# A change to a kernel

A Trainium2 kernel in raw Bass. Each change is traced through the code before it is run; then its result is given, and at the end why.

## The inputs

From the reference program:

~~~python
kernel_name = 'mk_xattn_ffn_d2_seqx_r4_5bd88a'
~~~

The reference program's inputs, by name, type and shape:

~~~text
x: float32 [4, 1024, 256]
ctx_768: float32 [4, 64, 192]
L0_xattn_w_q: float32 [256, 1024]
L0_xattn_w_kv: float32 [192, 2048]
L0_xattn_w_out: float32 [1024, 256]
L0_xattn_b_out: float32 [256]
L0_ffn_w_gate: float32 [768, 256]
L0_ffn_w_up: float32 [768, 256]
L0_ffn_w_down: float32 [256, 768]
L1_xattn_Wq: float32 [256, 1024]
L1_xattn_Wk: float32 [192, 1024]
L1_xattn_Wv: float32 [192, 1024]
L1_xattn_Wo: float32 [1024, 256]
L1_xattn_bo: float32 [256]
L1_xattn_q_down: float32 [256, 32]
L1_xattn_q_up: float32 [32, 1024]
L1_xattn_q_alpha: float32 [1]
L1_xattn_k_down: float32 [192, 32]
L1_xattn_k_up: float32 [32, 1024]
L1_xattn_k_alpha: float32 [1]
L1_xattn_v_down: float32 [192, 32]
L1_xattn_v_up: float32 [32, 1024]
L1_xattn_v_alpha: float32 [1]
L1_xattn_o_down: float32 [1024, 32]
L1_xattn_o_up: float32 [32, 256]
L1_xattn_o_alpha: float32 [1]
L1_xattn_Wk_ipa: float32 [192, 1024]
L1_xattn_Wv_ipa: float32 [192, 1024]
L1_ffn_Wr: float32 [256, 8]
L1_ffn_br: float32 [8]
L1_ffn_W1: float32 [8, 256, 1024]
L1_ffn_b1: float32 [8, 1024]
L1_ffn_W2: float32 [8, 1024, 256]
L1_ffn_b2: float32 [8, 256]
~~~

## The kernel

This version passes the check below. Parts that the changes do not touch are left out, as marked.

~~~python
from contextlib import ExitStack
import concourse.bass as bass
from concourse import mybir
F32 = mybir.dt.float32
I16 = mybir.dt.int16
I32 = mybir.dt.int32
U16 = mybir.dt.uint16
U32 = mybir.dt.uint32
F16 = mybir.dt.float16
ALU = mybir.AluOpType
ACT = mybir.ActivationFunctionType
AX = mybir.AxisListType
RMAX = bass.bass_isa.ReduceOp.max
P = 128
B, S, D = 4, 1024, 256
T = B * S
NT = T // P
# ... lines 18 to 61 left out
def need(eng, sem, n):
    if not (isinstance(n, int) and n <= 0):
# ... lines 64 to 72 left out
def there(t, n):
    return not isinstance(t, int) or 0 <= t < n
# ... lines 75 to 422 left out
    fold["odown"] = place(NP * RANK).rearrange("p (t r) -> p t r", t=NP)
    fold["alpha"] = place(2)
    fold["oup"] = place(D, RANK)
    fold["up"] = place(INNER, RANK)
    order += [(fold["down"], w["q_down"].rearrange("(t p) r -> p t r", p=P), taken[0])]
    for n, key in enumerate(("q_alpha", "o_alpha")):
        order += [(fold["alpha"][:, n:n + 1], w[key].unsqueeze(0).to_broadcast([P, 1]), taken[0])]
    order += [(fold["odown"], w["o_down"].rearrange("(t p) r -> p t r", p=P), taken[0]), (fold["oup"], w["o_up"], taken[0]),
              (fold["up"], w["q_up"], taken[0])]
    taken[0] = NP * B * P + 8 * INNER + 2 * INNER
    fold["WqT"] = place(NP * D).rearrange("p (j d) -> p j d", j=NP)
    fold["in_order"], fold["loads"] = order, len(order)
    fold["in"], fold["clear"] = a.sem("fold_in"), a.sem("fold_clear")
    return fold
def rstd_of(nc, tag, stats, mv, rstd, nmr=None):
    with Scope(nc, tag) as s:
        ve, sd = s.sb("ve", [P, NT]), s.sb("sd", [P, NT])
        m, a, b, c = s.sem("m"), s.sem("a"), s.sem("b"), s.sem("c")
        block = s.block()
        @block.vector
        def _(dve):
            for t in range(NT):
                last = nc.vector.bn_aggr(mv[:, t, :], stats[:, t, :])
            last.then_inc(m, 1)
            dve.wait_ge(m, 1)
            nc.vector.tensor_scalar(ve[:, :], mv[:, :, 1], EPS, None, ALU.add).then_inc(a, 1)
            dve.wait_ge(b, 1)
            nc.vector.reciprocal(rstd[:, :], sd[:, :]).then_inc(c, 1)
            if nmr is not None:
                dve.wait_ge(c, 1)
                nc.vector.scalar_tensor_tensor(out=nmr[:, :], in0=mv[:, :, 0], scalar=-1.0, in1=rstd[:, :],
                                               op0=ALU.mult, op1=ALU.mult)
        @block.scalar
        def _(act):
            act.wait_ge(a, 1)
            nc.scalar.activation(sd[:, :], ve[:, :], ACT.Sqrt).then_inc(b, 1)
def in_steps_by(eng, n, lead, lag, u, step):
    for k in range(-lead, u):
        step(k, k % u)
    with eng.Fori(1, n // u - 1, 1) as i:
        for j in range(u):
            step(u * i + j, j)
    for k in range(n - u, n + lag):
        step(k, k % u)
def attention(nc, tag, groups, bias_in, x_res, mv, rstd, nmr, stats, ident, M, VW, unscale, experts_w=None, ssq=None, w1=None, totals=None,
              quant=None, used=(), ahead=None):
    assert NT == 4 * E
    NG = len(groups)
    NS = 4
    with Scope(nc, tag) as s:
        xn = s.sb("xn", [P, 2, D])
        xnT_hi, xnT_lo = ([s.sb(f"xnT_{n}{j}", [P, DT, P], F16) for j in range(2)] for n in ("hi", "lo"))
        sc = [s.sb(f"sc{j}", [P, H, KV]) for j in range(NS)]
        mx = s.sb("mx", [P, NS, H, NG])
        sm = s.sb("sm", [P, NS, H, NG])
        ri = s.sb("ri", [P, NS, H, NG])
        pT_hi, pT_lo = ([s.sb(f"pT_{n}{j}", [P, NP, P], F16) for j in range(2)] for n in ("hi", "lo"))
        bias = s.sb("bias", [P, D])
        ps_xT = s.ps("ps_xT", [P, CH])
        ps_s = [s.ps(f"ps_s{j}", [P, INNER]) for j in range(2)]
        ps_p = s.ps("ps_p", [P, NP, P])
        ps_y = s.ps("ps_y", [P, CH])
        names = ("bias_s", "xn_r", "xb_r", "xT_r", "xhi_r", "xlo_r", "sc_r", "ev_r", "mx_r", "sub_r", "exp_r", "sum_r",
                 "ri_r", "prob_r", "pT_r", "phi_r", "plo_r", "y_r", "res_r")
        (bias_s, xn_r, xb_r, xT_r, xhi_r, xlo_r, sc_r, ev_r, mx_r, sub_r, exp_r, sum_r,
         ri_r, prob_r, pT_r, phi_r, plo_r, y_r, res_r) = (s.sem(n) for n in names)
        if experts_w:
            half = [s.sb(f"half{j}", [P, WN // 2]) for j in range(3)]
            half_in = [s.sem(f"half_in{j}") for j in range(3)]
            ones, bm, scale1 = s.sb("ones", [P, P]), s.sb("bm", [P, 1]), s.sb("scale1", [P, 1])
            ones_r, ssq_r, arrived, bm_r, total_r, chain, scale_r, whi_r, wlo_r = (
                s.sem(n) for n in ("ones_r", "ssq_r", "arrived", "bm_r", "total_r", "chain", "scale_r", "whi_r", "wlo_r"))
        if quant:
            NB = FF * D // (P * QB)
            qw = quant["w"]
            bam, bsc, brs = (s.sb(n, [P, 3, NB]) for n in ("bam", "bsc", "brs"))
            top, gtop = s.sb("top", [P, 3]), s.sb("gtop", [P, 3])
            loaded = [s.sem(f"loaded{i}") for i in range(3)]
            top_r, gtop_r, fin = (s.sem(n) for n in ("top_r", "gtop_r", "fin"))
            stage = [s.sem(f"stage{j}") for j in range(2)]
# ... lines 503 to 510 stand in the diff
        def _(sp):
            sp.dma_start(bias[:, :], bias_in.unsqueeze(0).to_broadcast([P, D])).then_inc(bias_s, 16)
            if quant:
                for i, src in enumerate(quant["src"]):
                    sp.dma_start(qw[i].rearrange("p (o b) q -> p o (b q)", o=src.shape[0] // P),
                                 src.rearrange("(o p) i -> p o i", p=P)).then_inc(loaded[i], 16)
            def load_half(m, e, h):
                src = experts_w[m]
                rows = src.shape[1] // 2
                b = 2 if m else h
                sp.dma_start(half[b][:, :].rearrange("p (t n) -> p t n", n=src.shape[2]),
                             src[bass.ds(e, 1), h * rows:(h + 1) * rows, :].rearrange("o (t p) n -> p (o t) n", p=P)
                             ).then_inc(half_in[b], 16)
            if experts_w:
                load_half(1, 0, 0)
                load_half(0, 0, 0)
                load_half(0, 0, 1)
                sp.wait_ge(ssq_r, 1)
                load_half(1, 0, 1)
                for dst, src in ahead["loads"]:
                    sp.dma_start(dst, src).then_inc(ahead["in"], 16)
                for sem in used:
                    sp.sem_clear(sem)
                for e in range(1, E):
                    sp.wait_ge(ssq_r, 4 * e)
                    load_half(1, e, 0)
                    for h in range(2):
                        sp.wait_ge(wlo_r, 2 * e + h - 1)
                        load_half(0, e, h)
                    sp.wait_ge(ssq_r, 4 * e + 1)
                    load_half(1, e, 1)
                    sp.wait_ge(res_r, 4 * e)
                    ahead["copy"](sp, e - 1)
        @block.tensor
        def _(pe):
            def column_sums(e):
                need(pe, xhi_r, NS * e + 7 if not isinstance(e, int) else min(NS * e + 7, NT))
                need(pe, xlo_r, NS * e + 7 if not isinstance(e, int) else min(NS * e + 7, NT))
                pe.wait_ge(bm_r, e + 1)
                nc.tensor.matmul(ps_xT[:, D:D + 1], ones[:, :], bm[:, :], start=True, stop=True).then_inc(total_r, 1)
            def turn_x(t, j):
                pe.wait_ge(xn_r, t + 1)
                need(pe, xhi_r, t)
                need(pe, xlo_r, t)
                for d in range(DT):
                    last = nc.tensor.transpose(ps_xT[:, d * P:(d + 1) * P], xn[:, j, d * P:(d + 1) * P], ident[:, :])
                last.then_inc(xT_r, 1)
            def scores(t, j):
                pe.wait_ge(xhi_r, t + 1)
                pe.wait_ge(xlo_r, t + 1)
                need(pe, ev_r, t - 1)
                off = t // (NT // B) * INNER
                m = [x[:, :, :, :].rearrange("p d b n -> p d (b n)") for x in M]
                parts = [(xnT_hi[j], m[0]), (xnT_hi[j], m[1]), (xnT_lo[j], m[0])]
                for c in range(2):
                    for n, (d, (a, b)) in enumerate((d, p) for d in range(DT) for p in parts):
                        last = nc.tensor.matmul(ps_s[j][:, c * CH:(c + 1) * CH], a[:, d, :],
                                                b[:, d, bass.ds(off + c * CH, CH)],
                                                start=(n == 0), stop=(n == 3 * DT - 1))
                last.then_inc(sc_r, 1)
            def turn_probs(t, j):
                pe.wait_ge(prob_r, t + 1)
                for g in range(2):
                    need(pe, phi_r, 2 * (t - 1) + g + 1)
                    need(pe, plo_r, 2 * (t - 1) + g + 1)
                    for n in range(4 * g, 4 * g + 4):
                        last = nc.tensor.transpose(ps_p[:, n, :], sc[j][:, 2 * n:2 * n + 2, :], ident[:, :])
                    last.then_inc(pT_r, 1)
            def output(t, j):
                pe.wait_ge(phi_r, 2 * t + 2)
                pe.wait_ge(plo_r, 2 * t + 2)
                need(pe, res_r, t)
                off = t // (NT // B) * (NP * D)
                v = [x[:, :, :, :].rearrange("p b j n -> p (b j n)") for x in VW]
                for n in range(NP):
                    for i, (a, b) in enumerate(((pT_hi, v[0]), (pT_hi, v[1]), (pT_lo, v[0]))):
                        last = nc.tensor.matmul(ps_y[:, 0:D], a[j][:, n, :], b[:, bass.ds(off + n * D, D)],
# ... lines 588 to 601 stand in the diff
                    output(k - 1, (j + 1) % 2)
            if experts_w:
                pe.wait_ge(ones_r, 1)
            in_steps_by(nc.tensor, NT, 4, 1, NS, step)
        @block.scalar
        def _(act):
            def norm(t, j):
                need(act, xT_r, t - 1)
                nc.scalar.activation(xn[:, j, :], tile(x_res, t), ACT.Identity, bias=nmr[:, bass.ds(t, 1)],
                                     scale=rstd[:, bass.ds(t, 1)]).then_inc(xn_r, 1)
            def high_x(t, j):
                act.wait_ge(xT_r, t + 1)
                need(act, sc_r, t - 1)
                nc.scalar.mul(xnT_hi[j][:, :, :], turned(ps_xT), XN_SCALE).then_inc(xhi_r, 1)
            def take_scores(t, j):
                act.wait_ge(sc_r, t + 1)
                need(act, pT_r, 2 * (t - 3))
                nc.scalar.copy(sc[j][:, :, :], ps_s[j % 2][:, :].rearrange("p (h k) -> p h k", h=H)).then_inc(ev_r, 1)
            def high_p(t, j):
                need(act, y_r, t - 1)
                for g in range(2):
                    act.wait_ge(pT_r, 2 * t + g + 1)
                    nc.scalar.mul(pT_hi[j][:, 4 * g:4 * g + 4, :], ps_p[:, 4 * g:4 * g + 4, :], P_SCALE).then_inc(phi_r, 1)
            def exps(t, j):
                act.wait_ge(sub_r, t + 1)
                nc.scalar.activation(sc[j][:, :, :], sc[j][:, :, :], ACT.Exp, scale=unscale[:, 0:1]).then_inc(exp_r, 1)
            def squares(e, m, h):
                part = half[2] if m else half[h]
                if m:
                    act.wait_ge(half_in[2], 16 * (2 * e + h + 1))
                else:
                    act.wait_ge(half_in[h], 16 * (e + 1))
                act.sem_inc(arrived, 1)
                out = part[:, :] if m else w1[0][:, bass.ds(e, 1), h * (WN // 2):(h + 1) * (WN // 2)].rearrange("p a n -> p (a n)")
                nc.scalar.activation(out, part[:, :], ACT.Square, accum_out=ssq[:, bass.ds(2 * m * E + 2 * e + h, 1)]
                                     ).then_inc(ssq_r, 1)
            def high_w(e, h):
                act.wait_ge(scale_r, e + 1)
                nc.scalar.activation(w1[0][:, bass.ds(e, 1), h * (WN // 2):(h + 1) * (WN // 2)].rearrange("p a n -> p (a n)"),
                                     half[h][:, :], ACT.Copy, scale=scale1[:, 0:1]).then_inc(whi_r, 1)
            def weights(e, j):
                if j == 0:
                    squares(e, 1, 0)
                elif j == 1:
                    squares(e, 0, 0)
                    squares(e, 0, 1)
                elif j == 2:
                    squares(e, 1, 1)
                else:
                    high_w(e, 0)
                    high_w(e, 1)
# ... lines 653 to 664 stand in the diff
                    exps(k + 2, (j + 2) % NS)
                if experts_w and there(k, NT):
                    weights(k // NS, j)
            if experts_w:
                act.sem_inc(whi_r, 1)
            in_steps_by(nc.scalar, NT, 4, 0, NS, step)
        @block.vector
        def _(dve):
            def maxima(t, j):
                dve.wait_ge(ev_r, t + 1)
                for g, (lo, hi) in enumerate(groups):
                    last = nc.vector.tensor_reduce(mx[:, j, :, g], sc[j][:, :, lo:hi], AX.X, ALU.max)
                last.then_inc(mx_r, 1)
            def rest_x(t, j):
                dve.wait_ge(xhi_r, t + 1)
                nc.vector.scalar_tensor_tensor(out=xnT_lo[j][:, :, :], in0=turned(ps_xT), scalar=XN_SCALE,
                                               in1=xnT_hi[j][:, :, :], op0=ALU.mult, op1=ALU.subtract).then_inc(xlo_r, 1)
            def rest_p(t, j):
                for g in range(2):
                    dve.wait_ge(phi_r, 2 * t + g + 1)
                    nc.vector.scalar_tensor_tensor(out=pT_lo[j][:, 4 * g:4 * g + 4, :], in0=ps_p[:, 4 * g:4 * g + 4, :],
                                                   scalar=P_SCALE, in1=pT_hi[j][:, 4 * g:4 * g + 4, :],
                                                   op0=ALU.mult, op1=ALU.subtract).then_inc(plo_r, 1)
            def sums(t, j):
                dve.wait_ge(exp_r, t + 1)
                for g, (lo, hi) in enumerate(groups):
                    last = nc.vector.tensor_reduce(sm[:, j, :, g], sc[j][:, :, lo:hi], AX.X, ALU.add)
                last.then_inc(sum_r, 1)
            def inverses(t, j):
                dve.wait_ge(sum_r, t + 1)
                nc.vector.reciprocal(ri[:, j, :, :], sm[:, j, :, :]).then_inc(ri_r, 1)
            def residual(t):
                dve.wait_ge(y_r, t + 1)
                dve.wait_ge(xb_r, t + 1)
                nc.vector.scalar_tensor_tensor(out=tile(x_res, t), in0=ps_y[:, 0:D], scalar=unscale[:, 1:2],
                                               in1=tile(x_res, t), op0=ALU.mult, op1=ALU.add).then_inc(res_r, 1)
            def statistics(t):
                dve.wait_ge(res_r, t + 1)
                nc.vector.bn_stats(tile(stats, t), tile(x_res, t))
            def scale_of(e):
                dve.wait_ge(ssq_r, 4 * e + 3)
                nc.vector.tensor_tensor(bm[:, :], ssq[:, bass.ds(2 * e, 1)], ssq[:, bass.ds(2 * e + 1, 1)],
                                        ALU.add).then_inc(bm_r, 1)
            def total(e):
                if there(NS * e + 7, NT):
                    dve.wait_ge(xhi_r, NS * e + 8)
                dve.wait_ge(total_r, e + 1)
                nc.vector.tensor_scalar(totals[:, bass.ds(e, 1)], ps_xT[:, D:D + 1], 1e-30, None, ALU.max).then_inc(chain, 1)
            def scale_a(e):
                dve.wait_ge(whi_r, 2 * e + 1)
                dve.wait_ge(chain, 3 * e + 1)
                nc.vector.tensor_scalar(scale1[:, :].bitcast(I32), totals[:, bass.ds(e, 1)].bitcast(I32), 24, 23,
                                        ALU.logical_shift_right, ALU.logical_shift_left).then_inc(chain, 1)
            def scale_b(e):
                dve.wait_ge(chain, 3 * e + 2)
                nc.vector.reciprocal(scale1[:, :], scale1[:, :]).then_inc(chain, 1)
            def scale_c(e):
                dve.wait_ge(chain, 3 * e + 3)
                nc.vector.tensor_scalar(scale1[:, :], scale1[:, :], 2.0 ** (14 - 64), None, ALU.mult).then_inc(scale_r, 1)
            def low_w(g, h):
                e = g - 1
                dve.wait_ge(whi_r, 2 * g + h)
                part = [w[:, bass.ds(e, 1), h * (WN // 2):(h + 1) * (WN // 2)].rearrange("p a n -> p (a n)") for w in w1]
                nc.vector.scalar_tensor_tensor(out=part[1], in0=half[h][:, :], scalar=scale1[:, 0:1], in1=part[0],
                                               op0=ALU.mult, op1=ALU.subtract).then_inc(wlo_r, 1)
            def levels(i, part):
                half = slice(part % 2 * NB // 2, (part % 2 + 1) * NB // 2)
                wi, am, sc, rs = qw[i][:, half, :], bam[:, i, half], bsc[:, i, half], brs[:, i, half]
                per = [P, NB // 2, QB]
                if part < 2:
                    dve.wait_ge(loaded[i], 16)
                    nc.vector.tensor_reduce(am, wi, AX.X, ALU.max, apply_absolute_value=True).then_inc(stage[part], 1)
                elif part < 4:
                    dve.wait_ge(stage[part % 2], 6 * i + 1)
                    if part == 3:
                        nc.vector.tensor_reduce(top[:, i:i + 1], bam[:, i, :], AX.X, ALU.max).then_inc(top_r, 1)
                    nc.vector.tensor_scalar(sc, am, 1.0 / 7.0, 1e-12, ALU.mult, ALU.max).then_inc(stage[part % 2], 1)
                    dve.wait_ge(stage[part % 2], 6 * i + 2)
                    nc.vector.reciprocal(rs, sc).then_inc(stage[part % 2], 1)
                    dve.wait_ge(stage[part % 2], 6 * i + 3)
                    nc.vector.tensor_tensor(wi, wi, rs.unsqueeze(2).to_broadcast(per), ALU.mult).then_inc(stage[part % 2], 1)
                elif part < 6:
                    dve.wait_ge(stage[part % 2], 6 * i + 4)
                    nc.vector.tensor_scalar(wi, wi, MAGIC, MAGIC, ALU.add, ALU.subtract).then_inc(stage[part % 2], 1)
                    dve.wait_ge(stage[part % 2], 6 * i + 5)
                    nc.vector.tensor_scalar(wi, wi, 7.0, -8.0, ALU.min, ALU.max).then_inc(stage[part % 2], 1)
                else:
                    dve.wait_ge(stage[part % 2], 6 * i + 6)
                    nc.vector.tensor_tensor(wi, wi, sc.unsqueeze(2).to_broadcast(per), ALU.mult)
            def powers():
                un, up = quant["un"], quant["up"]
                dve.wait_ge(gtop_r, 1)
                nc.vector.tensor_scalar(gtop[:, :], gtop[:, :], 1e-20, None, ALU.max).then_inc(fin, 1)
                dve.wait_ge(fin, 1)
                nc.vector.tensor_scalar(gtop[:, :].bitcast(I32), gtop[:, :].bitcast(I32), EXPONENT, None,
                                        ALU.bitwise_and).then_inc(fin, 1)
                dve.wait_ge(fin, 2)
                nc.vector.tensor_scalar(un[:, :], gtop[:, :], 2.0 ** -14, None, ALU.mult)
                nc.vector.reciprocal(up[:, :], gtop[:, :]).then_inc(fin, 1)
# ... lines 764 to 770 stand in the diff
                if experts_w and j == 0 and there(k - NS, NT):
                    low_w(k // NS, 0)
                    low_w(k // NS, 1)
                if experts_w and j == 2 and there(k, NT):
                    scale_of(k // NS)
                if there(k + 1, NT):
                    sums(k + 1, (j + 1) % NS)
                if there(k - 2, NT):
                    statistics(k - 2)
                if there(k + 1, NT):
                    inverses(k + 1, (j + 1) % NS)
                if quant and 3 <= k < 27:
                    levels((k - 3) // 8, (k - 3) % 8)
                if there(k + 3, NT):
# ... lines 785 to 792 stand in the diff
                if there(k, NT):
                    rest_p(k, j % 2)
                if experts_w and j == 3 and there(k, NT):
                    scale_c(k // NS)
            if quant:
                for k in range(-4, NT + 2):
                    step(k, k % NS)
                powers()
            else:
                in_steps_by(nc.vector, NT, 4, 2, NS, step)
        @block.gpsimd
        def _(pool):
            def against(t, j, what, op, sem):
                for g, (lo, hi) in enumerate(groups):
                    part = sc[j][:, :, lo:hi]
                    last = nc.gpsimd.tensor_tensor(part, part, what[:, j, :, g].unsqueeze(2).to_broadcast([P, H, hi - lo]), op)
                last.then_inc(sem, 1)
            def subtract(t, j):
                pool.wait_ge(mx_r, t + 1)
                against(t, j, mx, ALU.subtract, sub_r)
            def normalise(t, j):
                pool.wait_ge(ri_r, t + 1)
                against(t, j, ri, ALU.mult, prob_r)
            def add_bias(t):
                pool.wait_ge(xn_r, t + 1)
                nc.gpsimd.tensor_tensor(tile(x_res, t), tile(x_res, t), bias[:, :], ALU.add).then_inc(xb_r, 1)
            def step(k, j):
                if there(k + 1, NT):
                    normalise(k + 1, (j + 1) % NS)
                if there(k + 3, NT):
                    subtract(k + 3, (j + 3) % NS)
                if there(k + 4, NT):
                    add_bias(k + 4)
            if experts_w:
                nc.gpsimd.memset(ones[:, :], 1.0).then_inc(ones_r, 1)
            pool.wait_ge(bias_s, 16)
            in_steps_by(nc.gpsimd, NT, 4, 0, NS, step)
            if quant:
                pool.wait_ge(top_r, 3)
                nc.gpsimd.partition_all_reduce(gtop[:, :], top[:, :], P, RMAX).then_inc(gtop_r, 1)
def quantise_input(nc, x_res, stats, mv, rstd, nmr, scale_x, inv, xT, ident, w, up, WgT, WuT, WdT):
    TC = CH // P
    NM = 9
    with Scope(nc, "qx") as s:
        xn = [s.sb(f"xn{j}", [P, TC, D]) for j in range(2)]
        am, top, gm = s.sb("am", [P, NC]), s.sb("top", [P, 1]), s.sb("gm", [P, 1])
        ve, sd = s.sb("ve", [P, NT]), s.sb("sd", [P, NT])
        ps = [s.ps(f"ps{j}", [P, DT, CH]) for j in range(2)]
        ring = s.ps("ring", [P, 4, CH])
        c, xn_r, am_r, top_r, gm_r, t_r, e_r, made, high_r, moved, aggr_r, ve_r, sd_r, rs_r, nmr_r = (
            s.sem(n) for n in ("c", "xn_r", "am_r", "top_r", "gm_r", "t_r", "e_r", "made", "high_r", "moved",
                               "aggr_r", "ve_r", "sd_r", "rs_r", "nmr_r"))
        block = s.block()
        def parts(m):
            i, g = divmod(m, 3)
            if i < 2:
                return i, [x[:, :, 2 * g * P:(2 * g + 2) * P] for x in (WgT, WuT)[i]]
            return i, [x[:, 2 * g:2 * g + 2, :] for x in WdT]
        def banked(m):
            return ring[:, m % 4, :].rearrange("p (d n) -> p d n", d=2)
        @block.scalar
        def _(act):
            def high(m):
                i, (hi, lo) = parts(m)
                act.wait_ge(made, m + 1)
                nc.scalar.activation(hi, banked(m), ACT.Copy, scale=up[:, i:i + 1]).then_inc(high_r, 1)
            def norm(g):
                need(act, t_r, g - 1)
                need(act, am_r, g - 1)
                for i in range(TC):
                    t = TC * g + i
                    last = nc.scalar.activation(xn[g % 2][:, i, :], x_res[:, t, :], ACT.Identity,
                                                bias=nmr[:, t:t + 1], scale=rstd[:, t:t + 1])
                last.then_inc(xn_r, 1)
            high(0)
            high(1)
            act.wait_ge(ve_r, 1)
            nc.scalar.activation(sd[:, :], ve[:, :], ACT.Sqrt).then_inc(sd_r, 1)
            high(2)
            act.wait_ge(nmr_r, 1)
# ... lines 873 to 879 left out
        def _(pe):
# ... lines 881 to 892 left out
            def turn_x(g):
                pe.wait_ge(xn_r, g + 1)
                need(pe, e_r, g - 1)
                for d in range(DT):
                    for i in range(TC):
                        last = nc.tensor.transpose(ps[g % 2][:, d, i * P:(i + 1) * P],
                                                   xn[g % 2][:, i, d * P:(d + 1) * P], ident[:, :])
                last.then_inc(t_r, 1)
            for m in range(4):
                turn_w(m)
            for g in range(NC):
                turn_x(g)
# ... lines 905 to 950 left out
def gated_mlp(nc, x_res, stats, scale_x, inv, xT, xq, WgT, WuT, WdT, un, up_dram, gate, fold, l1, ctxT, room, used):
# ... lines 952 to 954 left out
    with Scope(nc, "gm") as s:
# ... lines 956 to 983 left out
        ps = s.ps("bank", [P, FT, CH])
# ... lines 985 to 990 left out
        with Scope(nc, "gu") as z:
# ... lines 992 to 1029 left out
            def _(act):
                def high_x(n):
                    act.wait_ge(lv_r, n + 1)
                    nc.scalar.copy(chunk(xq[0], n), lv[n % 2]).then_inc(xhi_r, 1)
# ... lines 1034 to 1054 left out
                high_x(0)
                high_x(1)
                act.wait_ge(cg_r, 1)
                for k in range(NC):
                    for h in range(2):
                        gate_out(2 * k + h)
                    if k + 2 < NC:
                        high_x(k + 2)
# ... lines 1063 to 1072 left out
            def _(dve):
# ... lines 1074 to 1076 left out
                def rest_x(n):
                    dve.wait_ge(xhi_r, n + 1)
                    nc.vector.tensor_tensor(chunk(xq[1], n), lv[n % 2], chunk(xq[0], n),
                                            ALU.subtract).then_inc(xlo_r, 1)
# ... lines 1081 to 1087 left out
                rest_x(0)
                whole(2)
                rest_x(1)
                for k in range(NC):
                    if k + 3 < NC:
                        whole(k + 3)
                    if k + 2 < NC:
                        rest_x(k + 2)
# ... lines 1096 to 1343 left out
    NS = 4
# ... lines 1345 to 1637 left out
def experts(nc, b2, b1T, eid, x_res, w1, w2, unscale, ident, xs, acc, table):
    Q = TR // P
    with Scope(nc, "ex") as s:
# ... lines 1641 to 1671 left out
        def _(sp):
# ... lines 1673 to 1678 left out
            def step(k, j):
                if there(k + 3, NTL):
# ... lines 1681 to 1685 left out
        def _(pe):
            def turn_x(i, j):
                pe.wait_ge(row_in[j], 16 * (i // 2 + 1))
                need(pe, xlo_r, i)
                for d in range(DT):
                    for q in range(Q):
                        last = nc.tensor.transpose(ps_t[:, d, q * P:(q + 1) * P], row[j][:, q, d * P:(d + 1) * P], ident[:, :])
                last.then_inc(t_r, 1)
# ... lines 1694 to 1720 left out
            def step(k, j):
                if there(k + 2, NTL):
                    turn_x(k + 2, j)
                if there(k + 1, NTL):
                    up(k + 1, (j + 1) % 2)
                if there(k, NTL):
# ... lines 1727 to 1729 left out
        def _(act):
            def high_x(i, j):
                act.wait_ge(t_r, i + 1)
                need(act, h_mm, 2 * (i - 1))
                nc.scalar.mul(xT_hi[j][:, :, :], ps_t[:, :, :], XN_SCALE).then_inc(xhi_r, 1)
# ... lines 1735 to 1744 left out
            def step(k, j):
                if there(k + 2, NTL):
                    high_x(k + 2, j)
                if there(k + 1, NTL):
# ... lines 1749 to 1751 left out
        def _(dve):
# ... lines 1753 to 1766 left out
            def rest_x(i, j):
                dve.wait_ge(xhi_r, i + 1)
                nc.vector.scalar_tensor_tensor(out=xT_lo[j][:, :, :], in0=ps_t[:, :, :], scalar=XN_SCALE,
                                               in1=xT_hi[j][:, :, :], op0=ALU.mult, op1=ALU.subtract).then_inc(xlo_r, 1)
# ... lines 1771 to 1779 left out
            def weigh(i, j):
                e = look_up(nc.vector, 1, i, E - 1)
                if isinstance(i, int) and i == 0:
# ... lines 1783 to 1792 left out
            def step(k, j):
                if there(k + 2, NTL):
                    rest_x(k + 2, j)
                if there(k - 1, NTL):
                    weigh(k - 1, (j + 1) % 2)
                if there(k, NTL):
                    keep_meta(k, j)
                if there(k + 1, NTL):
# ... lines 1801 to 1918 left out
~~~

## The check

Each version is built for the chip and then run in the instruction-level simulator with its race detector on. The run must end, and the outputs must be finite and agree with the reference within bounds. A version can fail by a data race, a semaphore race, a deadlock, NaN or inf, wrong values, a read of memory that it has not written, or a refusal by the build. The simulator fills memory that was never written with NaN and refuses most reads of bytes that still belong to an earlier tile.

## Change 1, to the kernel above

~~~diff
--- before.py
+++ after.py
@@ -503,8 +503,6 @@
         block = s.block()
         def tile(buf, t):
             return buf[:, bass.ds(t, 1), :].rearrange("p o d -> p (o d)")
-        def opening(k):
-            return isinstance(k, int) and k < 0
         def turned(ps):
             return ps[:, 0:D].rearrange("p (d n) -> p d n", d=DT)
         @block.sync
@@ -588,14 +586,12 @@
                                                 start=(n == 0 and i == 0), stop=(n == NP - 1 and i == 2))
                 last.then_inc(y_r, 1)
             def step(k, j):
-                if opening(k):
+                if there(k + 4, NT):
                     turn_x(k + 4, j % 2)
                 if there(k + 3, NT):
                     scores(k + 3, (j + 3) % 2)
                 if experts_w and j == 3 and there(k, NT):
                     column_sums(k // NS)
-                if there(k + 4, NT) and not opening(k):
-                    turn_x(k + 4, j % 2)
                 if there(k, NT):
                     turn_probs(k, j)
                 if there(k - 1, NT):
@@ -653,12 +649,10 @@
             def step(k, j):
                 if there(k + 4, NT):
                     norm(k + 4, j % 2)
-                if opening(k):
+                if there(k + 4, NT):
                     high_x(k + 4, j % 2)
                 if there(k + 3, NT):
                     take_scores(k + 3, (j + 3) % NS)
-                if there(k + 4, NT) and not opening(k):
-                    high_x(k + 4, j % 2)
                 if there(k, NT):
                     high_p(k, j % 2)
                 if there(k + 2, NT):
@@ -764,7 +758,7 @@
                 dve.wait_ge(fin, 3)
                 nc.vector.tensor_scalar(up[:, :], up[:, :], 2.0 ** 14, None, ALU.mult)
             def step(k, j):
-                if opening(k):
+                if there(k + 4, NT):
                     rest_x(k + 4, j % 2)
                 if there(k - 2, NT):
                     residual(k - 2)
@@ -785,8 +779,6 @@
                     maxima(k + 3, (j + 3) % NS)
                 if experts_w and j == 3 and there(k, NT):
                     total(k // NS)
-                if there(k + 4, NT) and not opening(k):
-                    rest_x(k + 4, j % 2)
                 if experts_w and j == 3 and there(k, NT):
                     scale_a(k // NS)
                     scale_b(k // NS)
~~~

### Trace

1. Hunks, in the diff's order.
   - 503: removes helper `opening(k)`.
   - 588 (PE): `turn_x(k + 4)` now comes first in every step, before `scores(k + 3)` and `column_sums`. It touches `ps_xT[:, 0:256]` and `xT_r`, and waits on `xn_r`, `xhi_r` and `xlo_r`.
   - 653 (ACT): `high_x(k + 4)` precedes `take_scores(k + 3)` in every step. It reads `ps_xT`, writes `xnT_hi`, and increments `xhi_r`.
   - 764 (DVE): `rest_x(k + 4)` comes first in every step. It reads `ps_xT`, writes `xnT_lo`, and increments `xlo_r`.
   - 785 (DVE): the late `rest_x` between `total` and `scale_a` is gone.

2. Name and bounds. The printed body of `attention` has no remaining use of `opening`. The guards `there(k + 4, NT)` keep t within 0..31, because NT = 32 and k = 28..31 gives t = 32..35, which is rejected. For k < 0 the order is the same as before. The first changed step is k = 0.

3. Could the new order deadlock in an ordinary step k?
   - PE `turn_x(k+4)` waits for `xn_r` k+5, from ACT `norm(k+4)` at the head of ACT step k. It also needs `xhi_r` and `xlo_r` at k+4, from step k-1.
   - ACT `high_x(k+4)` waits for `xT_r` k+5, from the head of PE step k, and needs `sc_r` k+3, from `scores(k+2)` in PE step k-1.
   - DVE `rest_x(k+4)` waits for `xhi_r` k+5, from ACT step k. `residual(k-2)` waits for `y_r` k-1, from `output(k-2)` in PE step k-1.
   - PE step k-1 must finish first. Its `turn_probs(k-1)` waits for `prob_r` k, from pool step k-2. Its `output(k-2)` needs `res_r` k-2, from `residual(k-3)` in DVE step k-1, which now follows `rest_x(k+3)`. That waits for `xhi_r` k+4 from the head of ACT step k-1, whose transpose is at the head of PE step k-1, before `output`. No cycle forms.

4. Could it deadlock in the weight step, k = 3, e = 0? `column_sums(0)` waits for `bm_r` 1, from `scale_of(0)` in DVE step 2. `total(0)` waits for `xhi_r` 8, from `high_x(7)` in ACT step 3, which precedes `high_w`, and for `total_r` 1. `scale_a` waits for `whi_r` 1, which `act.sem_inc(whi_r, 1)` supplies. `high_w` waits for `scale_r` 1, from `scale_c` after `rest_p(3)`. `rest_p(3)` needs `high_p(3)`, earlier in ACT step 3. All of this makes progress.

5. Are SBUF buffers overwritten early? `high_x(t)` writes `xnT_hi[t%2]`, last read by `scores(t-2)`. `need(act, sc_r, t - 1)` covers tiles through t-2. `rest_x(t)` writes `xnT_lo[t%2]` after `xhi_r` t+1, so it inherits that order. `norm(t)` writes `xn[t%2]` after `xT_r` t-1, so tile t-2 has been transposed. These are closed by those waits.

6. The `ps_xT` bank is shared by four parties: the transposes (columns 0..255), their two readers, `column_sums`, which writes column 256 (`ps_xT[:, D:D + 1]`), and `total`, which reads column 256. The tile is [P, CH] fp32. `CH` is defined in omitted lines, but `scores` writes CH columns in one matmul, so CH ≤ 512 and the tile occupies at most 2 KiB. Columns 0..255 and 256 are then within one bank if the tile starts on one. The Trainium skill states that a TensorE write and a ScalarE or VectorE access to one bank and quadrant at the same time is a collision even at disjoint columns. The question is what separates `column_sums` from the readers.

7. Old order at k = 3: `column_sums(0)` waits for `xhi_r` 7 and `xlo_r` 7, so tiles 0..6 have been read by both engines. Tile 7 had not been transposed. `turn_x(7)` followed on the same queue, so `high_x(7)` and `rest_x(7)`, gated by its `xT_r`, came after the sum matmul.

8. New order at k = 3:
   - PE: `turn_x(7)` increments `xT_r` to 8, then `scores(6)`, then `column_sums(0)`.
   - ACT: `high_x(7)` waits for `xT_r` 8 and `sc_r` 6 (from `scores(5)`), then reads `ps_xT`.
   - DVE: `rest_x(7)` reads `ps_xT` after `xhi_r` 8.
   - `column_sums(0)` still asks only for `xhi_r` 7 and `xlo_r` 7, both already required by `turn_x(7)`.

   Does another wait give the order? `scores(6)` waits for `xhi_r` 7, `xlo_r` 7 and `ev_r` 5. The last is `take_scores(4)`, from ACT step 1. `bm_r` 1 comes from `scale_of(0)` in DVE step 2, before `rest_x(7)` in DVE step 3. None includes `high_x(7)` or `rest_x(7)`. In the other direction, neither reader waits for `total_r` or for `sc_r` 7. The sum matmul is therefore unordered with both reads in the same bank.

9. Might time hide it? `scores(6)` runs 12 matmuls between the transpose and the sum, so ACT may usually finish first. That is no wait or completion edge, and a stalled ACT or DVE would overlap. The missing edge is what a race detector looks for.

10. Middle trip, k = 15, e = 3: `turn_x(19)` precedes `column_sums(3)`, which needs 19 on both counters while the tile-19 readers bring them to 20. The gap is the same. At k = 31, e = 7, the guard drops `turn_x(35)` and min gives 32, so all tiles are read and the last sum is safe. Seven of the eight sums are exposed, e = 0..6.

11. Does `turn_x(k+5)` race with `total(e)`, now that `xlo_r` k+5 arrives before `total`? `turn_x(8)` also waits for `xn_r` 9, from `norm(8)` in ACT step 4, queued behind `high_w(0)`. `high_w(0)` waits for `scale_r` 1, which follows `total(0)` through `chain`. This side is closed.

12. Values: `column_sums` with start=True clears written-bits but not data, so tile 7's transposed values remain. `total` reads column 256 only after `total_r`. Where timing is benign the numbers come out right, so wrong values are not the first expectation.

13. Weighing. Slots, waits and progress hold. The fault needs `experts_w`; the call is in omitted lines, but the printed branch exists for it. The forecast is a data race on the `ps_xT` bank: the `column_sums(0)` matmul against `high_x(7)` on ACT, and likewise `rest_x(7)` on DVE, first met at k = 3. The thresholds NS*e+7 were one tile short once the transpose moved ahead.

Verdict before the run: it fails with a data race (chance of passing: 4 in 100).

### Result

The version failed with a data race.

~~~text
PsumBankConflict: PSUM bank conflict (core 0): Activation READ(at1_ps_xT) and the earlier PE WRITE(at1_ps_xT) both use PSUM bank 0, partitions 0-31, and nothing orders them: the earlier instruction is PE instruction #3163 and engine Activation is only synchronized with PE instructions through #3150.
Prior Instruction I-5951 :  PE Matmult wait:S[at1_bm_r]>=1 out=[dt.float32@at1_ps_xT_set+256:[[512, 128], [1, 1]]] in=[dt.float32@at1_bm_set:[[1, 128], [1, 1]], dt.float32@at1_ones_set:[[128, 128], [1, 128]]] start_tensor_calc=True stop_tensor_calc=True tile_size=(128, 128) tile_position=(0, 0)  update:S[at1_total_r]++1
Current Instruction I-7060 : ACT Activation wait:S[at1_sc_r]>=6 out=[dt.float16@at1_xnT_hi1_set:[[256, 128], [1, 256]]] in=[dt.float32@at1_ps_xT_set:[[512, 128], [1, 256]], 0, 1024, 0] func=ActivationFunctionType.Identity  update:S[at1_xhi_r]++1
~~~

## Trying a fix

Step 8 found it: the write is `column_sums(0)`, waiting for `at1_bm_r` 1 (PE #3163); the read is `high_x(7)`, waiting for `at1_sc_r` 6. ACT knows PE only through #3150, 13 earlier: twelve `scores(6)` matmuls plus the sum put that at the last `turn_x(7)` transpose.

~~~diff
--- before.py
+++ after.py
@@ -543,6 +543,6 @@
         def _(pe):
             def column_sums(e):
-                need(pe, xhi_r, NS * e + 7 if not isinstance(e, int) else min(NS * e + 7, NT))
-                need(pe, xlo_r, NS * e + 7 if not isinstance(e, int) else min(NS * e + 7, NT))
+                need(pe, xhi_r, NS * e + 8 if not isinstance(e, int) else min(NS * e + 8, NT))
+                need(pe, xlo_r, NS * e + 8 if not isinstance(e, int) else min(NS * e + 8, NT))
                 pe.wait_ge(bm_r, e + 1)
                 nc.tensor.matmul(ps_xT[:, D:D + 1], ones[:, :], bm[:, :], start=True, stop=True).then_inc(total_r, 1)
~~~

Count 8 on both counters puts the reads of tile 7 before the first sum, and likewise for later sums; the last stays at 32. The new risk is deadlock, but `high_x(7)` and `rest_x(7)` need only `turn_x(7)`, `scores(5)` and earlier steps. `turn_x(8)` still follows `total(0)` through `scale_r` and `xn_r`. A hidden fault elsewhere is the remaining doubt. Chance of passing: 93 in 100.

The patched version passed the check.

The pass bears out the forecast: with `NS * e + 8` on both counters the check found no missing order, deadlock or other fault; the patched version was not run on a chip. The patch cures the fault and keeps the early `turn_x(k + 4)`. It gives up the overlap of the sum, and of the PE work behind it, with `high_x` and `rest_x` of tile 4e+7. The two changed lines were not tested apart. By the code the `xlo_r` line alone would order both readers, because `rest_x(t)` waits for `xhi_r` t+1 before it increments `xlo_r`.

## Why change 1 failed

The deciding rule, in the message and the Trainium skill's PSUM page, is that accesses are kept apart by bank and quadrant, not by column. Before the change the queue gave that order: the sum came ahead of the transpose whose `xT_r` released tile 7's readers. The page reports an error, and mostly wrong data for the reader, when a TensorE write meets a ScalarE or VectorE read. On a chip the run can end in that error with wrong data if the two accesses overlap; this version was not run on one.

The trace in hindsight. The forecast was right. Steps 7, 8 and 10 decided it and hold. The result bears out step 9: the 12 matmuls supply no ordering. The message names only the ACT pair; the DVE pair with `rest_x(7)` and the later sums are not reported. The patched version's two thresholds cover both readers and every sum. Step 6 inferred the size of `ps_xT` without the line defining `CH`; the message's row of 512 floats and bank 0 bear it out. The call that sets `experts_w` was left out, and the `at1_bm_r` wait in the message confirms that the branch was built.

To carry over. When a transpose is moved ahead of another TensorE write into the same PSUM bank and quadrant, recount the waits: the other write must be ordered after the readers that the moved transpose now releases, or those readers after the write, even where the columns are disjoint.
